# A change to a kernel

A Trainium2 kernel in raw Bass. Each change is traced through the code before it is run; then its result is given, and at the end why.

## The inputs

From the reference program:

~~~python
kernel_name = 'mk_gnn_ffn_d2_gnn_r8_9b8248'
~~~

The reference program's inputs, by name, type and shape:

~~~text
x: float32 [6250, 256]
src: int32 [100000]
dst: int32 [100000]
edge_attr_128: float32 [100000, 128]
L0_gnn_W: float32 [256, 8, 32]
L0_gnn_att_src: float32 [8, 32]
L0_gnn_att_dst: float32 [8, 32]
L0_gnn_bias: float32 [256]
L0_ffn_gamma: float32 [256]
L0_ffn_beta: float32 [256]
L0_ffn_Wr: float32 [256, 8]
L0_ffn_br: float32 [8]
L0_ffn_W1: float32 [8, 256, 512]
L0_ffn_b1: float32 [8, 512]
L0_ffn_W2: float32 [8, 512, 256]
L0_ffn_b2: float32 [8, 256]
L1_gnn_W_edge: float32 [128, 256]
L1_gnn_b_edge: float32 [256]
L1_gnn_W1: float32 [256, 256]
L1_gnn_b1: float32 [256]
L1_gnn_W2: float32 [256, 256]
L1_gnn_b2: float32 [256]
L1_gnn_eps: float32 []
L1_gnn_gamma: float32 [256]
L1_gnn_beta: float32 [256]
L1_ffn_router_w1: float32 [256, 128]
L1_ffn_router_b1: float32 [128]
L1_ffn_router_w2: float32 [128, 6]
L1_ffn_router_b2: float32 [6]
L1_ffn_expert_w1: float32 [6, 256, 256]
L1_ffn_expert_b1: float32 [6, 256]
L1_ffn_expert_w2: float32 [6, 256, 256]
L1_ffn_expert_b2: float32 [6, 256]
L1_ffn_expert_w3: float32 [6, 256, 256]
L1_ffn_expert_b3: float32 [6, 256]
~~~

## The kernel

This version passes the check below. Parts that the changes do not touch are left out, as marked.

~~~python
import concourse.bass as bass
from concourse import mybir
from contextlib import ExitStack
fp32 = mybir.dt.float32
bf16 = mybir.dt.bfloat16
i32 = mybir.dt.int32
i16 = mybir.dt.int16
u32 = mybir.dt.uint32
ALU = mybir.AluOpType
ACT = mybir.ActivationFunctionType
AX = mybir.AxisListType
P = 128
N = 6250
D = 256
KD = D // P
E = 100000
HEADS = 8
# ... lines 18 to 22 left out
NT = -(-N // P)
FULL_T = N // P
TAIL = N - FULL_T * P
CB = 8
EB = CB * P
NB = -(-E // EB)
NCH = NB * CB
LAST_E = E - (NB - 1) * EB
CQ = -(-NCH // P)
LAST_ROWS = NCH - (CQ - 1) * P
COUNT_AT, FURTHER_AT = 6, 12
BODIES_FIELD = 255
FIELD, FURTHER_FIELD = 63, (1 << 14) - 1
# ... lines 36 to 41 left out
EN = ET * P
PARTS = 3
# ... lines 44 to 49 stand in the diff
MSG = HEADS * HW
SC = 2 * CB
NS = NCH // SC
SLOTS = 4
PT = PARTS * 2 * HEADS
# ... lines 55 to 62 left out
def gather_semaphore(nc, mem, name):
    return mem.top.enter_context(nc.semaphore(name))
# ... lines 65 to 70 left out
    mem.used = []
def body_pairs(eng, mem, body):
    at = slice(body, body + 1) if isinstance(body, int) else bass.ds(body, 1)
    word = eng.value_load(mem.ranges[0:1, at])
    first = eng.snap((word & FIELD).with_bounds(min_val=0, max_val=NT - 1))
    count = eng.snap(((word >> COUNT_AT) & FIELD).with_bounds(min_val=1, max_val=NT))
# ... lines 77 to 84 stand in the diff
    out = []
    for word in words:
        first = eng.snap((word & FIELD).with_bounds(min_val=0, max_val=NT - 1))
        count = eng.snap(((word >> COUNT_AT) & FIELD).with_bounds(min_val=1, max_val=NT))
        further = eng.snap(((word >> FURTHER_AT) & FURTHER_FIELD).with_bounds(min_val=0, max_val=NB * (NT - 1)))
        out.append((first, count, further))
    return out
def phase_front(nc, mem, a):
    WN = MSG + HEADS
    XB, HB_ = 2, 2
    with ExitStack() as ctx:
        sb = lambda n, s, d=fp32: ctx.enter_context(nc.sbuf_tensor(f"fr_{n}", s, d))
        pb = lambda n, s: ctx.enter_context(nc.psum_tensor(f"fr_{n}", s, fp32))
        sem = lambda n: new_semaphore(nc, mem, ctx, f"fr_{n}")
# ... lines 99 to 106 left out
        any_falls, unsorted = sb("any_falls", [P, 1]), sb("unsorted", [1, 1])
        first_reset = sb("first_reset", [1, 1])
# ... lines 109 to 114 stand in the diff
        ends = sb("ends", [NS, 2, SC * P])
        any_end = sb("any_end", [NS, 2, SC])
# ... lines 117 to 132 left out
        made, zeroed, x_tail_in = sem("made"), sem("zeroed"), sem("x_tail_in")
        shortened = sem("shortened")
        x_in = [sem(f"x_in{n}") for n in range(NR)]
# ... lines 136 to 141 stand in the diff
        xs_ready, tr_done, xt_ready = sem("xs_ready"), sem("tr_done"), sem("xt_ready")
        h_done, h_taken, a_taken = sem("h_done"), sem("h_taken"), sem("a_taken")
        h_stored = [sem(f"h_stored{s}") for s in range(HB_)]
        block = ctx.enter_context(nc.Block(no_gpsimd_drain=True))
# ... lines 146 to 149 left out
        QUADS = [(of, q, min(4, CQ - q)) for of in range(2) for q in range(0, CQ, 4)]
# ... lines 151 to 176 left out
        def _(sp):
# ... lines 178 to 199 left out
            for w in range(2):
                sp.dma_start(mem.range_flat[w, :].rearrange("(q b) -> q b", b=BQ), mm_t[:, w, :]).then_inc(back, 16)
            sp.wait_ge(stored, 80)
            for w in range(2):
                sp.dma_start(ends[:, w, :], mem.reset_flat[w:w + NCH * P].rearrange("(k e) -> k e", k=NS)).then_inc(ends_in, 16)
# ... lines 205 to 210 stand in the diff
            sp.dma_start(mem.chain_flat[:, :], chain_rows[:, :, :, :].rearrange("k w h c -> k (w h c)")).then_inc(chain_out, 16)
            sp.dma_start(mem.flags_flat[:, :], flags[:, :]).then_inc(chain_out, 16)
# ... lines 213 to 220 left out
        def _(dve):
# ... lines 222 to 309 left out
            dve.wait_ge(tr, 1)
            for w, op in ((0, ALU.min), (1, ALU.max)):
# ... lines 312 to 320 stand in the diff
            norms(5)
            dve.wait_ge(ends_in, 32)
            v.tensor_reduce(any_end[:, :, :], ends[:, :, :].rearrange("k w (c e) -> k w c e", e=P), AX.X, ALU.min).then_inc(ends_step, 1)
            v.tensor_scalar(flags[:, 2:3], ends[:, 0, 0:1], 0.0, None, ALU.is_equal).then_inc(ends_step, 1)
# ... lines 325 to 335 left out
            for n, (of, q, nq) in enumerate(QUADS):
                w = min(nq * P, NCH - q * P)
                dve.wait_ge(tr, n + 2)
                v.tensor_copy((mem.src_idx, mem.dst_e)[of][:, q * P:q * P + w], ps_e[:, 0:w]).then_inc(ev, 1)
# ... lines 340 to 349 stand in the diff
            v.tensor_tensor_scan(so_far[:, :], counts[:, :], counts[:, :], 0.0, ALU.add, ALU.bypass).then_inc(step, 1)
            dve.wait_ge(step, 12)
            v.tensor_copy(packs[:, 1, :], plus_one[:, :]).then_inc(step, 1)
            v.tensor_tensor(packs[:, 2, :], so_far[:, :], counts[:, :], ALU.subtract).then_inc(step, 1)
            dve.wait_ge(step, 14)
            v.tensor_scalar(packs[:, 1, :], packs[:, 1, :], COUNT_AT, None, ALU.arith_shift_left).then_inc(step, 1)
            v.tensor_scalar(packs[:, 2, :], packs[:, 2, :], FURTHER_AT, None, ALU.arith_shift_left).then_inc(step, 1)
# ... lines 357 to 368 stand in the diff
            pe.wait_ge(made, 2)
# ... lines 370 to 475 left out
def tile_at(tensor, t, w=None):
    if isinstance(t, int):
        return tensor[:, t, :] if w is None else tensor[:, t, 0:w]
    ap = tensor[:, bass.ds(t, 1), :] if w is None else tensor[:, bass.ds(t, 1), 0:w]
    return ap.rearrange("p a f -> p (a f)")
# ... lines 481 to 487 stand in the diff
        do(2 * i + 1, 1, i)
    do(NB - 2, 0, NB // 2 - 1)
    do(NB - 1, 1, NB // 2 - 1)
def cols(tensor, at, n):
    return tensor[:, at:at + n] if isinstance(at, int) else tensor[:, bass.ds(at, n)]
# ... lines 493 to 500 left out
def phase_node_scores(nc, mem, msg, landed):
    with ExitStack() as ctx:
        sb = lambda n, s, d=fp32: ctx.enter_context(nc.sbuf_tensor(f"ns_{n}", s, d))
        sem = lambda n: new_semaphore(nc, mem, ctx, f"ns_{n}")
# ... lines 505 to 518 left out
        start, split, cleared = sem("start"), sem("split"), sem("cleared")
        ends_ready, ends_turned, ends_taken = sem("ends_ready"), sem("ends_turned"), sem("ends_taken")
        inside_ready, found, added = sem("inside_ready"), sem("found"), sem("added")
        spread_ready, turned, taken, step = sem("spread_ready"), sem("turned"), sem("taken"), sem("step")
# ... lines 523 to 531 left out
        def _(pool):
            for j in range(AHEAD):
# ... lines 534 to 549 stand in the diff
                    nc.vector.tensor_copy(ends[:, 1, :], cols(mem.dst_e, c, 1).to_broadcast([P, P])).then_inc(ends_ready, 1)
# ... lines 551 to 561 left out
                    nc.vector.tensor_copy(spread[:, :, :], a_src[:, :].unsqueeze(2).to_broadcast([P, HEADS, P]))\
# ... lines 563 to 570 stand in the diff
                        dve.wait_ge(step, q * STEPS + 1)
                        nc.vector.tensor_scalar(outside[:, :], inside[:, :], BIG, -BIG, ALU.mult, ALU.add).then_inc(step, 1)
# ... lines 573 to 585 left out
            nc.vector.scalar_tensor_tensor(limit, limit, NEG_SLOPE, limit, op0=ALU.mult, op1=ALU.max).then_inc(split, 1)
# ... lines 587 to 593 stand in the diff
                    nc.vector.tensor_tensor(rest[:, k, :, :], left, part, ALU.subtract).then_inc(split, 1)
# ... lines 595 to 597 left out
        def _(pe):
            def body(b):
# ... lines 600 to 614 left out
def phase_attention(nc, mem, acc, msg, landed):
    LEAD = 3
    with ExitStack() as ctx:
        sb = lambda n, s, d=fp32: ctx.enter_context(nc.sbuf_tensor(f"at_{n}", s, d))
        sem = lambda n: new_semaphore(nc, mem, ctx, f"at_{n}")
        member = [sb(f"member{k}", [P, CB, P]) for k in range(3)]
        first_t = sb("first_t", [P, 2, EB], bf16)
# ... lines 622 to 627 stand in the diff
        score, shift, above = sb("score", [P, HEADS, SC]), sb("shift", [P, HEADS, SC]), sb("above", [P, HEADS, SC])
# ... lines 629 to 631 left out
        early, fall, scale, scale_1 = (sb(n, [1, HEADS]) for n in ("early", "fall", "scale", "scale_1"))
        ps_a = ctx.enter_context(nc.psum_tensor("at_ps", [P, 3, 512], fp32))
        ps_s = ctx.enter_context(nc.psum_tensor("at_pss", [P, 2, 512], fp32))
        ps_t = ctx.enter_context(nc.psum_tensor("at_pst", [P, 512], fp32))
        ps_c = ctx.enter_context(nc.psum_tensor("at_psc", [P, 512], fp32))
        ps_r = ctx.enter_context(nc.psum_tensor("at_psr", [P, 512], fp32))
# ... lines 638 to 650 stand in the diff
        dst_in = [sem(f"dst_in{s}") for s in range(2)]
# ... lines 652 to 670 left out
        def has(n, k):
            return not isinstance(k, int) or k + n < NS
# ... lines 673 to 692 left out
        def _(pool):
            for k in range(NS):
                if k >= SLOTS:
                    pool.wait_ge(slot_read, k - SLOTS + 1)
                for j in range(AHEAD if k == 0 else 0, SC):
                    gather_rows(pool, mem, msg, landed, k, j)
# ... lines 699 to 727 stand in the diff
                                                  ps_s[:, p, 0:CB * PT].rearrange("p (c k h) -> p c h k", c=CB, k=PARTS),
# ... lines 729 to 773 left out
            def shift_scores(k, s, i):
# ... lines 775 to 778 left out
                nc.vector.tensor_tensor(shift[:, :, :], score[:, :, :], above[:, :, :], ALU.subtract).then_inc(shifted, 1)
# ... lines 780 to 789 stand in the diff
                nc.vector.tensor_tensor(part[:, :, 0:HD], part[:, :, 0:HD],
                                        part[:, :, HD:HW].to_broadcast([P, HC * HEADS, HD]), ALU.mult).then_inc(msg_done, 1)
            def rescale(k, pairs):
                first, _, further = pairs
                dve.wait_ge(scale_spread, k + 1)
                dve.wait_ge(first_out, 2 * k + 2)
                dve.wait_ge(more_out, further + 1)
# ... lines 797 to 814 stand in the diff
                dve.wait_ge(first_spread, 2 * k + 2)
                dve.wait_ge(more_spread, further + count)
# ... lines 817 to 825 left out
            def body(k, s, i):
                nxt = later(1, k, s, i)
# ... lines 828 to 844 stand in the diff
                rescale(k, pairs[0])
                weigh(k, s, 2)
                if has(1, k):
# ... lines 848 to 862 stand in the diff
            pe.wait_ge(made, 2)
            def spread_scores(k, pairs, free=None):
                pe.wait_ge(taken, k)
                if free is not None:
# ... lines 867 to 886 stand in the diff
                nc.tensor.transpose(turn, score[:, :, :].rearrange("p h c -> p (h c)"), mem.ident[:, :]).then_inc(turned, 1)
            def cross_chunks(k):
                pe.wait_ge(scanned, 4 * k + 2)
                nc.tensor.matmul(ps_c[0:1, 0:VW], run_f[:, P - 1:P], mem.perm[:, 0, :], start=True, stop=False, skip_group_check=True)
# ... lines 891 to 904 left out
            def spread_scale(k):
                pe.wait_ge(scale_ready, k + 1)
                pe.wait_ge(first_ready, 2 * k + 1)
                nc.tensor.matmul(ps_r[:, 0:HEADS], member[0][0:1, 0, :], scale_1[:, :], start=True, stop=True).then_inc(scale_spread, 1)
# ... lines 909 to 915 stand in the diff
                    pe.wait_ge(first_ready, 2 * k + p + 1)
                    pe.wait_ge(first_out, 2 * k + p + 1)
# ... lines 918 to 936 stand in the diff
            spread_scores(2, two_pairs(nc, pe, mem, 4))
# ... lines 938 to 940 left out
            def body(k, s, i):
# ... lines 942 to 945 left out
                pairs = two_pairs(nc, pe, mem, 2 * k)
                if has(1, k):
                    cross_chunks(k + 1)
                first_half(k, s, 0, 1)
                if has(1, k):
# ... lines 951 to 973 stand in the diff
            def scale_of(k):
                act.wait_ge(chained, CHAINED * k + 5)
                nc.scalar.activation(scale[:, :], fall[:, :], ACT.Exp).then_inc(scale_in, 1)
# ... lines 977 to 1005 stand in the diff
def phase_route(nc, mem, a, m, src):
    NE, BUFS = m.experts, 3
    with ExitStack() as ctx:
        sb = lambda n, s, d=fp32: ctx.enter_context(nc.sbuf_tensor(f"{m.name}r_{n}", s, d))
        pb = lambda n, s: ctx.enter_context(nc.psum_tensor(f"{m.name}r_{n}", s, fp32))
        sem = lambda n: new_semaphore(nc, mem, ctx, f"{m.name}r_{n}")
# ... lines 1012 to 1017 left out
        part = lambda n: sb(n, [P, RT, NE])
# ... lines 1019 to 1022 left out
        diff, ex, sums = sb("diff", [P, NT]), sb("ex", [P, NT]), sb("sums", [P, NT])
        pos = sb("pos", [P, NR, 2, RT], i32)
        before = sb("before", [P, P])
        chosen, so_far, keep = (sb(n, [P, NE, RT + 1]) for n in ("chosen", "so_far", "keep"))
        counts, groups_f, ends = sb("counts", [1, NE]), sb("groups_f", [1, NE]), sb("ends", [1, NE])
# ... lines 1028 to 1047 left out
        w_in, made, xs_ready, tr_done, xt_ready = sem("w_in"), sem("made"), sem("xs_ready"), sem("tr_done"), sem("xt_ready")
        rh_done, rh_ready, r_done, l_read = sem("rh_done"), sem("rh_ready"), sem("r_done"), sem("l_read")
        step, raised, softened, exp_in, exp_done = sem("step"), sem("raised"), sem("softened"), sem("exp_in"), sem("exp_done")
# ... lines 1051 to 1452 left out
        ins = nc.scalar.activation(xT[:, k, 0:w], ps_t[:, k, 0:w], ACT.Identity,
                                   bias=m.gb[:, 1, k:k + 1], scale=m.gb[:, 0, k:k + 1])
    return ins
def phase_experts(nc, mem, a, m):
    NE, LAYERS = m.experts, len(m.weights)
    HB, hiddens = m.HB, m.hiddens
    HPG = hiddens * HB
    with ExitStack() as ctx:
        sb = lambda n, s, d=fp32: ctx.enter_context(nc.sbuf_tensor(f"{m.name}e_{n}", s, d))
        pb = lambda n, s: ctx.enter_context(nc.psum_tensor(f"{m.name}e_{n}", s, fp32))
        sem = lambda n: new_semaphore(nc, mem, ctx, f"{m.name}e_{n}")
# ... lines 1464 to 1485 left out
        def groups(eng, do, start=None):
# ... lines 1487 to 1592 left out
def phase_combine(nc, mem, m, out=None):
# ... lines 1594 to 1598 left out
        sb = lambda n, s, d=fp32: ctx.enter_context(nc.sbuf_tensor(f"{m.name}c_{n}", s, d))
        sem = lambda n: new_semaphore(nc, mem, ctx, f"{m.name}c_{n}")
# ... lines 1601 to 1647 left out
        sb = lambda n, s: ctx.enter_context(nc.sbuf_tensor(f"cn_{n}", s, fp32))
        sem = lambda n: new_semaphore(nc, mem, ctx, f"cn_{n}")
# ... lines 1650 to 1755 left out
def sparse_moe(nc, mem, a, m, src, out=None):
    with ExitStack() as ctx:
        sb = lambda n, s, d=fp32: ctx.enter_context(nc.sbuf_tensor(f"{m.name}_{n}", s, d))
# ... lines 1759 to 1779 left out
def phase_edge_messages(nc, mem, a, acc):
    RING = 4
    with ExitStack() as ctx:
        sb = lambda n, s, d=fp32: ctx.enter_context(nc.sbuf_tensor(f"em_{n}", s, d))
        pb = lambda n, s: ctx.enter_context(nc.psum_tensor(f"em_{n}", s, fp32))
        sem = lambda n: new_semaphore(nc, mem, ctx, f"em_{n}")
        We = sb("We", [P, D])
        msg = sb("msg", [P, RING, CB, D])
        attr = sb("attr", [P, 2, CB, ED])
        attr_t = sb("attr_t", [P, 2, EB])
        member = [sb(f"member{k}", [P, CB, P]) for k in range(3)]
        ps_t = pb("pst", [P, 2, HC * P])
        ps_e = [pb(f"pse{s}", [P, HC, D]) for s in range(2)]
        ps_a = pb("psa", [P, 2, 512])
        cleared, w_in, part_in = sem("cleared"), sem("w_in"), sem("part_in")
        tr_done, at_ready, e_done = sem("tr_done"), sem("at_ready"), sem("e_done")
        add_done, relu_done = sem("add_done"), sem("relu_done")
        first_ready, more_ready = sem("first_ready"), sem("more_ready")
        summed, acc_done, slot_read = sem("summed"), sem("acc_done"), sem("slot_read")
# ... lines 1799 to 1801 left out
        def batches(eng, do):
            rounds = (NB - 3) // RING
            with eng.Fori(0, rounds) as i:
                for s in range(RING):
                    do(RING * i + s, s, i)
            for b in range(rounds * RING, NB):
                do(b, b % RING, b // RING)
        def is_further(r):
            return (r + (P // 2 - 2)) >> 6
# ... lines 1811 to 1828 left out
        def _(pool):
            for b in range(NB):
# ... lines 1831 to 1833 left out
                for j in range(CB):
                    c = b * CB + j
                    pool.indirect_dma_start(msg[:, s, j, :], None, mem.xn_table[:, :],
                                            bass.IndirectOffsetOnAxis(ap=mem.src_idx[:, c:c + 1].bitcast(u32), axis=0))\
                        .then_inc(landed[s], 16)
        @block.vector
        def _(dve):
# ... lines 1841 to 1854 stand in the diff
                    half = slice(h * HC, (h + 1) * HC)
# ... lines 1856 to 1880 stand in the diff
            pe.sem_inc(tr_done, 4)
            pe.sem_inc(e_done, 4)
            pe.sem_inc(summed, 1)
# ... lines 1884 to 1901 left out
            def products(bank, marks, s, b):
                for j in range(CB):
                    if bank == 0 and j % HC == 0:
                        pe.wait_ge(relu_done, 2 * b + (j // HC + 1))
                    ins = nc.tensor.matmul(ps_a[:, bank, 0:D], marks[:, j, :], msg[:, s, j, :], start=(j == 0), stop=(j == CB - 1))
                return ins
# ... lines 1908 to 1915 left out
            def body(b, s, i):
# ... lines 1917 to 1920 left out
                first, count, before, further = body_pairs(pe, mem, b)
# ... lines 1922 to 1949 left out
def hidden_of(acc, g, k, j=0, nt=None):
# ... lines 1951 to 1953 left out
def phase_node_hidden(nc, mem, a, acc, scale, shift):
    NQ = NG + 1
    with ExitStack() as ctx:
        sb = lambda n, s, d=fp32: ctx.enter_context(nc.sbuf_tensor(f"ml_{n}", s, d))
        pb = lambda n, s: ctx.enter_context(nc.psum_tensor(f"ml_{n}", s, fp32))
        sem = lambda n: new_semaphore(nc, mem, ctx, f"ml_{n}")
# ... lines 1960 to 1974 left out
        seen, step, rooted = sem("seen"), sem("step"), sem("rooted")
# ... lines 1976 to 2067 left out
        def _(act):
# ... lines 2069 to 2073 left out
            def first(g):
# ... lines 2075 to 2096 left out
def build(nc, a, out):
    mem = Mem()
    mem.NBP = CQ * BQ
    top = ExitStack()
    with top:
        sb = lambda n, s, d=fp32: top.enter_context(nc.sbuf_tensor(n, s, d))
        mem.x_sorted = nc.dram_tensor("x_sorted", [8 * REGION, XW], fp32, kind="Internal").ap()
        mem.y_table = nc.dram_tensor("y_table", [2 * NT * P + 2 * GN, D], fp32, kind="Internal").ap()
        mem.tick = top.enter_context(nc.semaphore("tick"))
        mem.used, mem.top = [], top
        dr = lambda n, s, d=fp32: nc.dram_tensor(n, s, d, kind="Internal").ap()
        mem.dst_flat, mem.reset_flat = dr("dst_flat", [NCH * P], i16), dr("reset_flat", [NCH * P + 1])
        mem.chain_flat, mem.flags_flat = dr("chain_flat", [NS, 2 * P]), dr("flags_flat", [NS, 3])
        mem.range_flat = dr("range_flat", [2, mem.NBP], i32)
        mem.h_table, mem.xn_table = dr("h_table", [NT * P, MSG]), dr("xn_table", [NT * P, D])
        mem.ident = sb("ident", [P, P])
        mem.perm = sb("perm", [P, 2, VW])
        mem.flags = sb("flags", [1, NS, 3])
        mem.iota_row = sb("iota_row", [P, P])
        mem.node_id = sb("node_id", [P, NT])
        mem.neg_base = sb("neg_base", [P, NT])
# ... lines 2118 to 2133 stand in the diff
            msg = mem.room[:, :].rearrange("p (s c f) -> p s c f", s=SLOTS, c=SC)
            landed = [gather_semaphore(nc, mem, "at_landed" + str(s)) for s in range(SLOTS)]
            phase_node_scores(nc, mem, msg, landed)
# ... lines 2137 to 2183 left out
~~~

## The check

Each version is built for the chip and then run in the instruction-level simulator with its race detector on. The run must end, and the outputs must be finite and agree with the reference within bounds. A version can fail by a data race, a semaphore race, a deadlock, NaN or inf, wrong values, a read of memory that it has not written, or a refusal by the build. The simulator fills memory that was never written with NaN and refuses most reads of bytes that still belong to an earlier tile.

## Change 1, to the kernel above

~~~diff
--- before.py
+++ after.py
@@ -44,6 +44,7 @@
 EN_BITS = EN.bit_length() - 1
 RT = 7
 NR = NT // RT
+NA = NT + 1
 XW = D + 2
 REGION = NT * P + GN
 HW = HD + 1
@@ -77,8 +78,6 @@
     further = eng.snap(((word >> FURTHER_AT) & FURTHER_FIELD).with_bounds(min_val=0, max_val=NB * (NT - 1)))
     before = eng.snap(further + body)
     return first, count, before, further
-def pairs_loop(eng, mem, body):
-    return body_pairs(eng, mem, body)[0:3]
 def two_pairs(nc, eng, mem, body):
     at = slice(body, body + 2) if isinstance(body, int) else bass.ds(body, 2)
     _, words = nc.values_load_multi_w_load_instructions(mem.ranges[0:1, at], engines=[eng.engine])
@@ -109,6 +108,10 @@
         row_min, row_max = sb("row_min", [P, CQ]), sb("row_max", [P, CQ])
         mm = sb("mm", [CQ, 2, BQ])
         mm_i, mm_t = sb("mm_i", [CQ, 2, BQ], i32), sb("mm_t", [CQ, 2, BQ], i32)
+        base_i, turn_i, past_i = (sb(n, [P, mem.NBP], i32) for n in ("base_i", "turn_i", "past_i"))
+        base_f, turn_f, past_f = (sb(n, [P, mem.NBP]) for n in ("base_f", "turn_f", "past_f"))
+        rel_i, low_i, dst_i = (sb(n, [P, NCH], i32) for n in ("rel_i", "low_i", "dst_i"))
+        first_f = sb("first_f", [1, mem.NBP], i32)
         flat, flat_f = sb("flat", [1, 2, mem.NBP], i32), sb("flat_f", [1, 2, mem.NBP])
         counts, plus_one, so_far = (sb(n, [1, mem.NBP]) for n in ("counts", "plus_one", "so_far"))
         packs = sb("packs", [1, 3, mem.NBP], i32)
@@ -136,6 +139,7 @@
         filled, loaded, step, next_step = sem("filled"), sem("loaded"), sem("step"), sem("next_step")
         tr, tr_falls, ev = sem("tr"), sem("tr_falls"), sem("ev")
         stored, back, ends_in, ends_step = sem("stored"), sem("back"), sem("ends_in"), sem("ends_step")
+        windowed = sem("windowed")
         chain_out, flags_in = sem("chain_out"), sem("flags_in")
         w_in, prods, w_ready = sem("w_in"), sem("prods"), sem("w_ready")
         line, var_ready, rooted, normed = sem("line"), sem("var_ready"), sem("rooted"), sem("normed")
@@ -205,6 +209,7 @@
             store(2)
             sp.wait_ge(back, 32)
             sp.dma_start(flat[:, :, :], mem.range_flat[:, :].unsqueeze(0)).then_inc(back, 16)
+            sp.dma_start(base_i[:, :], mem.range_flat[0, :].partition_broadcast(P)).then_inc(back, 16)
             store(3)
             store(4)
             sp.wait_ge(ends_step, 9)
@@ -312,9 +317,10 @@
                 ins = v.tensor_reduce(mm[:, w, :], ps_m[0:CQ, w, :].rearrange("q (b c) -> q b c", c=CB), AX.X, op)
             ins.then_inc(ev, 1)
             dve.wait_ge(ev, 1)
-            v.tensor_copy(mm_i[:, :, :], mm[:, :, :]).then_inc(step, 1)
+            v.tensor_copy(mm_t[:, 0, :], mm[:, 0, :])
+            v.tensor_tensor(mm_i[:, 1, :], mm[:, 1, :], mm[:, 0, :], ALU.subtract).then_inc(step, 1)
             dve.wait_ge(step, 7)
-            v.tensor_scalar(mm_t[:, :, :], mm_i[:, :, :], 7, None, ALU.arith_shift_right).then_inc(step, 1)
+            v.tensor_scalar(mm_t[:, 1, :], mm_i[:, 1, :], 7, None, ALU.arith_shift_right).then_inc(step, 1)
             v.tensor_scalar(in_order[:, :], unsorted[:, :], -1.0, 1.0, ALU.mult, ALU.add).then_inc(next_step, 1)
             take(2)
             rows(5)
@@ -340,10 +346,31 @@
                 if n == 0:
                     norms(6)
                     take(4)
-            dve.wait_ge(back, 48)
-            v.tensor_copy(flat_f[:, :, :], flat[:, :, :]).then_inc(step, 1)
-            dve.wait_ge(step, 9)
-            v.tensor_tensor(counts[:, :], flat_f[:, 1, :], flat_f[:, 0, :], ALU.subtract).then_inc(step, 1)
+            dve.wait_ge(back, 64)
+            p_col = mem.node_id[:, 0:1]
+            batches = lambda t: t[:, :].rearrange("p (b c) -> p b c", c=CB)
+            v.tensor_copy(base_f[:, :], base_i[:, :]).then_inc(windowed, 1)
+            v.tensor_scalar(past_i[:, :], base_i[:, :], P - 1, None, ALU.bitwise_and).then_inc(windowed, 1)
+            v.tensor_copy(dst_i[:, :], mem.dst_e[:, :]).then_inc(windowed, 1)
+            v.tensor_copy(counts[:, :], flat[:, 1, :]).then_inc(step, 1)
+            v.tensor_scalar(first_f[:, :], flat[:, 0, :], 7, None, ALU.arith_shift_right).then_inc(step, 1)
+            dve.wait_ge(windowed, 3)
+            v.tensor_tensor(batches(rel_i), batches(mem.dst_e), base_f[:, 0:NB].unsqueeze(2).to_broadcast([P, NB, CB]),
+                            ALU.subtract).then_inc(windowed, 1)
+            v.tensor_scalar(turn_i[:, :], base_f[:, :], -1.0, p_col, ALU.mult, ALU.add).then_inc(windowed, 1)
+            v.tensor_copy(past_f[:, :], past_i[:, :]).then_inc(windowed, 1)
+            v.tensor_scalar(dst_i[:, :], dst_i[:, :], P - 1, None, ALU.bitwise_and).then_inc(windowed, 1)
+            dve.wait_ge(windowed, 7)
+            v.tensor_scalar(turn_i[:, :], turn_i[:, :], P - 1, None, ALU.bitwise_and).then_inc(windowed, 1)
+            v.tensor_scalar(low_i[:, :], rel_i[:, :], P - 1, None, ALU.bitwise_and).then_inc(windowed, 1)
+            v.tensor_scalar(mem.in_next[:, :], past_f[:, 0:NB], p_col, None, ALU.is_gt).then_inc(windowed, 1)
+            v.tensor_scalar(mem.in_first[:, :], past_f[:, 0:NB], p_col, None, ALU.is_le).then_inc(windowed, 1)
+            dve.wait_ge(windowed, 11)
+            v.tensor_copy(turn_f[:, :], turn_i[:, :]).then_inc(windowed, 1)
+            v.tensor_tensor(rel_i[:, :], rel_i[:, :], low_i[:, :], ALU.subtract).then_inc(windowed, 1)
+            dve.wait_ge(windowed, 13)
+            v.tensor_tensor(mem.node_of[:, :], turn_f[:, 0:NB], base_f[:, 0:NB], ALU.add).then_inc(windowed, 1)
+            v.tensor_tensor(mem.key_e[:, :], rel_i[:, :], dst_i[:, :], ALU.add).then_inc(windowed, 1)
             dve.wait_ge(step, 10)
             v.tensor_scalar(plus_one[:, :], counts[:, :], 1.0, None, ALU.add).then_inc(step, 1)
             dve.wait_ge(step, 11)
@@ -357,12 +384,13 @@
             dve.wait_ge(step, 16)
             v.tensor_tensor(packs[:, 0, :], packs[:, 1, :], packs[:, 2, :], ALU.bitwise_or).then_inc(step, 1)
             dve.wait_ge(step, 17)
-            v.tensor_tensor(mem.ranges[:, :], packs[:, 0, :], flat[:, 0, :], ALU.bitwise_or).then_inc(step, 1)
+            v.tensor_tensor(mem.ranges[:, :], packs[:, 0, :], first_f[:, :], ALU.bitwise_or).then_inc(step, 1)
             dve.wait_ge(flags_in, 16)
             v.tensor_scalar(mem.flags[:, :, 2], mem.flags[:, :, 2], in_order[:, 0:1], None, ALU.mult).then_inc(ends_step, 1)
             for n in range(5, NR):
                 take(n)
             dve.wait_ge(step, 18)
+            dve.wait_ge(windowed, 15)
             dve.wait_ge(ends_step, 10)
         @block.tensor
         def _(pe):
@@ -481,7 +509,7 @@
 def col(tensor, t):
     return tensor[:, t:t + 1] if isinstance(t, int) else tensor[:, bass.ds(t, 1)]
 def tile_of(first, r):
-    return (first + r).with_bounds(min_val=0, max_val=NT - 1)
+    return (first + r).with_bounds(min_val=0, max_val=NA - 1)
 def bodies(eng, do):
     with eng.Fori(0, NB // 2 - 1) as i:
         do(2 * i, 0, i)
@@ -534,16 +562,17 @@
                 gather_rows(pool, mem, msg, landed, 0, j)
         @block.scalar
         def _(act):
-            for t in range(0, NT, RT):
-                nc.scalar.activation(mem.acc[:, t:t + RT, :].rearrange("p t f -> p (t f)"),
-                                     mem.zeros[:, 0:1].to_broadcast([P, RT * MSG]), ACT.Copy).then_inc(cleared, 1)
-            act.wait_ge(cleared, NR)
+            for t in range(0, NA, RT):
+                n = min(RT, NA - t)
+                nc.scalar.activation(mem.acc[:, t:t + n, :].rearrange("p t f -> p (t f)"),
+                                     mem.zeros[:, 0:1].to_broadcast([P, n * MSG]), ACT.Copy).then_inc(cleared, 1)
+            act.wait_ge(cleared, NR + 1)
         @block.vector
         def _(dve):
             nc.vector.memset(best_src[:, :, :], -BIG).then_inc(start, 1)
-            dve.wait_ge(start, 1)
+            nc.vector.memset(mem.parts[:, NT, :], 0.0).then_inc(start, 1)
+            dve.wait_ge(start, 2)
             def body(b):
-                first, count, before = pairs_loop(dve, mem, b)
                 for j in range(CB):
                     c = b * CB + j
                     nc.vector.tensor_copy(ends[:, 0, :], cols(mem.src_idx, c, 1).to_broadcast([P, P])).then_inc(ends_ready, 1)
@@ -563,8 +592,8 @@
                         .then_inc(spread_ready, 1)
                     dve.wait_ge(turned, c + 1)
                     nc.vector.tensor_copy(rows[:, :, :].rearrange("p r e -> p (r e)"), ps[:, :]).then_inc(taken, 1)
-                    with dve.Fori(0, count) as r:
-                        q, t = before * CB + count * j + r, tile_of(first, r)
+                    with dve.Fori(0, NT) as t:
+                        q = c * NT + t
                         dve.wait_ge(taken, c + 1)
                         nc.vector.tensor_scalar(inside[:, :], end_rows[:, 1, :], col(mem.node_id, t), None,
                                                 ALU.is_equal).then_inc(step, 1)
@@ -587,7 +616,7 @@
             dve.wait_ge(split, 3)
             left = both[:, :, :]
             for k in range(PARTS):
-                part = mem.parts[:, :, k * 2 * HEADS:(k + 1) * 2 * HEADS]
+                part = mem.parts[:, 0:NT, k * 2 * HEADS:(k + 1) * 2 * HEADS]
                 nc.vector.tensor_copy(part, left).then_inc(split, 1)
                 dve.wait_ge(split, 2 * k + 4)
                 if k < PARTS - 1:
@@ -622,6 +651,8 @@
         more_t = sb("more_t", [P, EB], bf16)
         dst_row = sb("dst_row", [P, 2, EB], i16)
         zeros = sb("zeros", [P, P], bf16)
+        first_parts = sb("first_parts", [P, 2, 2, PT], bf16)
+        more_parts = sb("more_parts", [P, 2, PT], bf16)
         resets = sb("resets", [P, 2, 2, P])
         chain_reset = sb("chain_reset", [1, 2, 2 * P])
         of_dst = sb("of_dst", [P, 2, SC, 2 * HEADS])
@@ -638,13 +669,13 @@
         made, taken = sem("made"), sem("taken")
         first_marked, first_spread = sem("first_marked"), sem("first_spread")
         more_marked, more_spread = sem("more_marked"), sem("more_spread")
+        first_cut, more_cut = sem("first_cut"), sem("more_cut")
         scored, turned, scanned, crossed = sem("scored"), sem("turned"), sem("scanned"), sem("crossed")
         chained, carried, carry_in, turned_back = sem("chained"), sem("carried"), sem("carry_in"), sem("turned_back")
         shifted, weighted, msg_done = sem("shifted"), sem("weighted"), sem("msg_done")
         scale_in, scale_ready, scale_spread, rescaled = sem("scale_in"), sem("scale_ready"), sem("scale_spread"), sem("rescaled")
-        first_ready, first_read, first_summed, first_out = \
-            sem("first_ready"), sem("first_read"), sem("first_summed"), sem("first_out")
-        more_ready, more_read, more_summed, more_out = sem("more_ready"), sem("more_read"), sem("more_summed"), sem("more_out")
+        first_ready, first_summed, first_out = sem("first_ready"), sem("first_summed"), sem("first_out")
+        more_ready, more_summed, more_out = sem("more_ready"), sem("more_summed"), sem("more_out")
         slot_read = sem("slot_read")
         reset_in = [sem(f"reset_in{s}") for s in range(2)]
         chain_in = [sem(f"chain_in{s}") for s in range(2)]
@@ -699,29 +730,30 @@
         @block.vector
         def _(dve):
             dve.sem_inc(more_spread, 1)
-            dve.sem_inc(first_read, 2)
-            dve.sem_inc(more_read, 1)
+            dve.sem_inc(first_summed, 2)
+            dve.sem_inc(first_out, 2)
+            dve.sem_inc(more_out, 1)
             nc.vector.memset(zeros[:, :], 0.0).then_inc(made, 1)
             nc.vector.memset(bound[:, :, :], -BIG).then_inc(made, 1)
             dve.wait_ge(made, 2)
-            def mark(dst, b, t):
+            def mark(dst, b, r):
                 return nc.vector.scalar_tensor_tensor(dst[:, :, :], mem.iota_row[:, :].unsqueeze(1).to_broadcast([P, CB, P]),
-                                                      col(mem.neg_base, t),
-                                                      cols(mem.dst_e, b * CB, CB).unsqueeze(2).to_broadcast([P, CB, P]),
+                                                      col(mem.neg_base, r),
+                                                      cols(mem.key_e, b * CB, CB).unsqueeze(2).to_broadcast([P, CB, P]),
                                                       op0=ALU.subtract, op1=ALU.is_equal)
-            def mark_t(k, p, first):
+            def mark_t(k, p):
                 dve.wait_ge(dst_in[p], 16 * k + 16)
                 if not isinstance(k, int) or k > 0:
                     dve.wait_ge(first_spread, 2 * k + (p - 1))
-                nc.vector.tensor_scalar(first_t[:, p, :], dst_row[:, p, :], col(mem.node_id, first), None,
+                nc.vector.tensor_scalar(first_t[:, p, :], dst_row[:, p, :], col(mem.node_of, 2 * k + p), None,
                                         ALU.is_equal).then_inc(first_marked, 1)
-            def mark_more_t(p, pair):
-                first, count, further = pair
+            def mark_more_t(k, p, pair):
+                _, count, further = pair
                 with dve.If(count > 1):
                     with dve.Fori(1, count) as r:
                         dve.wait_ge(more_spread, further + r)
-                        nc.vector.tensor_scalar(more_t[:, :], dst_row[:, p, :],
-                                                col(mem.node_id, tile_of(first, r)), None, ALU.is_equal).then_inc(more_marked, 1)
+                        nc.vector.tensor_scalar(more_t[:, :], dst_row[:, p, :], col(mem.neg_base, r), col(mem.node_of, 2 * k + p),
+                                                ALU.add, ALU.is_equal).then_inc(more_marked, 1)
             def take_spread(k, s):
                 for p in range(2):
                     ins = nc.vector.tensor_reduce(of_dst[:, s % 2, p * CB:(p + 1) * CB, :],
@@ -780,10 +812,23 @@
             def scale_less_one(k):
                 dve.wait_ge(scale_in, k + 1)
                 nc.vector.tensor_scalar(scale_1[:, :], scale[:, :], 1.0, None, ALU.subtract).then_inc(scale_ready, 1)
-            def mark_first(k, p, first):
+            def mark_first(k, p):
                 b = 2 * k + p
-                dve.wait_ge(first_read, b + 1)
-                mark(member[p], b, first).then_inc(first_ready, 1)
+                dve.wait_ge(first_summed, b + 1)
+                mark(member[p], b, 0).then_inc(first_ready, 1)
+            def add_rows(bank, k, p, t):
+                b = 2 * k + p
+                nc.vector.scalar_tensor_tensor(tile_at(acc, t), ps_a[:, bank, 0:MSG], col(mem.in_first, b), tile_at(acc, t),
+                                               op0=ALU.mult, op1=ALU.add)
+                after = (t + 1).with_bounds(min_val=0, max_val=NA - 1)
+                return nc.vector.scalar_tensor_tensor(tile_at(acc, after), ps_a[:, bank, 0:MSG], col(mem.in_next, b),
+                                                      tile_at(acc, after), op0=ALU.mult, op1=ALU.add)
+            def add_first(k, p, pairs):
+                dve.wait_ge(first_out, 2 * k + p + 2)
+                dve.wait_ge(first_summed, 2 * k + p + 3)
+                if p == 0:
+                    dve.wait_ge(rescaled, k + 1)
+                add_rows(p, k, p, pairs[0]).then_inc(first_out, 1)
             def weigh(k, s, quarter):
                 dve.wait_ge(weighted, k + 1)
                 part = msg[:, s, quarter * HC:(quarter + 1) * HC, :].rearrange("p c (h w) -> p (c h) w", w=HW)
@@ -797,18 +842,21 @@
                 of_tile = tile_at(acc, first).rearrange("p (h w) -> p h w", w=HW)
                 nc.vector.scalar_tensor_tensor(of_tile, ps_r[:, 0:HEADS].unsqueeze(2).to_broadcast([P, HEADS, HW]), 1.0, of_tile,
                                                op0=ALU.add, op1=ALU.mult).then_inc(rescaled, 1)
-            def mark_further(k, p, pairs):
+            def further_windows(k, p, pairs):
                 first, count, further = pairs
                 with dve.If(count > 1):
                     with dve.Fori(1, count) as r:
-                        dve.wait_ge(more_read, further + r)
-                        mark(member[2], 2 * k + p, tile_of(first, r)).then_inc(more_ready, 1)
+                        dve.wait_ge(first_out, 2 * k + 4)
+                        dve.wait_ge(more_out, further + r)
+                        mark(member[2], 2 * k + p, r).then_inc(more_ready, 1)
+                        dve.wait_ge(more_summed, further + r)
+                        add_rows(2, k, p, tile_of(first, r)).then_inc(more_out, 1)
             def mark_step(k):
                 pairs = two_pairs(nc, dve, mem, 2 * k)
                 for p in range(2):
-                    mark_t(k, p, pairs[p][0])
+                    mark_t(k, p)
                 for p in range(2):
-                    mark_more_t(p, pairs[p])
+                    mark_more_t(k, p, pairs[p])
                 return pairs[1]
             for k in range(2):
                 _, count, further = mark_step(k)
@@ -828,17 +876,17 @@
                 pairs = two_pairs(nc, dve, mem, 2 * k)
                 if has(1, k):
                     scores(*nxt)
-                mark_first(k, 0, pairs[0][0])
+                mark_first(k, 0)
                 weigh(k, s, 0)
                 if has(1, k):
                     scan_chunks(*nxt)
                 if has(2, k):
                     take_spread(k + 2, (s + 2) % SLOTS)
-                mark_first(k, 1, pairs[1][0])
+                mark_first(k, 1)
                 weigh(k, s, 1)
                 if has(LEAD, k):
                     ahead = two_pairs(nc, dve, mem, 2 * k + 2 * LEAD)
-                    mark_t(k + LEAD, 0, ahead[0][0])
+                    mark_t(k + LEAD, 0)
                 if has(1, k):
                     scan_step(*nxt)
                     carry_over(*nxt)
@@ -848,15 +896,17 @@
                     scan_edges(*nxt)
                 weigh(k, s, 3)
                 if has(LEAD, k):
-                    mark_t(k + LEAD, 1, ahead[1][0])
+                    mark_t(k + LEAD, 1)
                 if has(1, k):
                     shift_scores(*nxt)
                     scale_less_one(k + 1)
-                mark_further(k, 0, pairs[0])
-                mark_further(k, 1, pairs[1])
+                add_first(k, 0, pairs[0])
+                add_first(k, 1, pairs[1])
+                further_windows(k, 0, pairs[0])
+                further_windows(k, 1, pairs[1])
                 if has(LEAD, k):
-                    mark_more_t(0, ahead[0])
-                    mark_more_t(1, ahead[1])
+                    mark_more_t(k + LEAD, 0, ahead[0])
+                    mark_more_t(k + LEAD, 1, ahead[1])
             steps(dve, body)
         @block.tensor
         def _(pe):
@@ -867,20 +917,24 @@
                     nc.tensor.matmul(ps_s[:, 0, 0:HEADS], zeros[:, :], zeros[:, 0:HEADS],
                                      start=True, stop=True, skip_group_check=True).then_inc(free, 1)
                 for p in range(2):
+                    pe.wait_ge(first_cut, 2 * k + (p + 1))
                     pe.wait_ge(first_marked, 2 * k + (p + 1))
                     for j in range(CB):
-                        ins = nc.tensor.matmul(ps_s[:, p, j * PT:(j + 1) * PT], first_t[:, p, j * P:(j + 1) * P],
-                                               tile_at(mem.parts, pairs[p][0]), start=(j == 0), stop=True, skip_group_check=True)
+                        for w in range(2):
+                            ins = nc.tensor.matmul(ps_s[:, p, j * PT:(j + 1) * PT], first_t[:, p, j * P:(j + 1) * P],
+                                                   first_parts[:, p, w, :], start=(j == 0 and w == 0), stop=True,
+                                                   skip_group_check=True)
                     ins.then_inc(first_spread, 1)
                 for p in range(2):
-                    first, count, further = pairs[p]
+                    _, count, further = pairs[p]
                     with pe.If(count > 1):
                         with pe.Fori(1, count) as r:
+                            pe.wait_ge(more_cut, further + r)
                             pe.wait_ge(more_marked, further + r)
                             for j in range(CB):
-                                ins = nc.tensor.matmul(ps_s[:, p, j * PT:(j + 1) * PT], more_t[:, j * P:(j + 1) * P],
-                                                       tile_at(mem.parts, tile_of(first, r)), start=False, stop=True,
-                                                       skip_group_check=True)
+                                for w in range(2):
+                                    ins = nc.tensor.matmul(ps_s[:, p, j * PT:(j + 1) * PT], more_t[:, j * P:(j + 1) * P],
+                                                           more_parts[:, w, :], start=False, stop=True, skip_group_check=True)
                             ins.then_inc(more_spread, 1)
             def turn_scores(k):
                 pe.wait_ge(scored, 2 * k + 2)
@@ -909,7 +963,7 @@
             def products(which, k, s, p, half):
                 for j in range(half * HC, (half + 1) * HC):
                     c = p * CB + j
-                    ins = nc.tensor.matmul(ps_a[:, which, 0:MSG], member[which][:, j, :], msg[:, s, c, :], start=(j == 0), stop=False)
+                    ins = nc.tensor.matmul(ps_a[:, which, 0:MSG], member[which][:, j, :], msg[:, s, c, :], start=(j == 0), stop=(j == CB - 1))
                 return ins
             def first_half(k, s, p, half):
                 if half == 0:
@@ -918,19 +972,14 @@
                 pe.wait_ge(msg_done, 4 * k + 2 * p + half + 1)
                 ins = products(p, k, s, p, half)
                 if half == 1:
-                    ins.then_inc(first_read, 1)
-            def add_so_far(which, t):
-                return nc.tensor.matmul(ps_a[:, which, 0:MSG], mem.ident[:, :], tile_at(acc, t), start=False, stop=True)
-            def further_tiles(k, s, p, pairs):
-                first, count, further = pairs
+                    ins.then_inc(first_summed, 1)
+            def further_windows(k, s, p, pairs):
+                _, count, further = pairs
                 with pe.If(count > 1):
                     with pe.Fori(1, count) as r:
                         pe.wait_ge(more_ready, further + r)
-                        pe.wait_ge(more_out, further + r)
                         products(2, k, s, p, 0)
-                        products(2, k, s, p, 1).then_inc(more_read, 1)
-                        pe.wait_ge(first_out, 2 * k + 4)
-                        add_so_far(2, tile_of(first, r)).then_inc(more_summed, 1)
+                        products(2, k, s, p, 1).then_inc(more_summed, 1)
             for k in range(2):
                 spread_scores(k, two_pairs(nc, pe, mem, 2 * k))
             turn_scores(0)
@@ -951,23 +1000,34 @@
                     carry_columns(k + 1)
                 if has(LEAD, k):
                     ahead = two_pairs(nc, pe, mem, 2 * k + 2 * LEAD)
-                pe.wait_ge(rescaled, k + 1)
-                add_so_far(0, pairs[0][0]).then_inc(first_summed, 1)
                 first_half(k, s, 1, 0)
                 if has(1, k):
                     turn_max(k + 1)
                 first_half(k, s, 1, 1)
-                pe.wait_ge(first_out, 2 * k + 3)
-                add_so_far(1, pairs[1][0]).then_inc(first_summed, 1)
-                further_tiles(k, s, 0, pairs[0])
-                further_tiles(k, s, 1, pairs[1])
+                further_windows(k, s, 0, pairs[0])
+                further_windows(k, s, 1, pairs[1])
                 if has(LEAD, k):
                     spread_scores(k + LEAD, ahead, slot_read)
             steps(pe, body)
         @block.scalar
         def _(act):
-            act.sem_inc(first_out, 2)
-            act.sem_inc(more_out, 1)
+            def cut(out, tile, k, p):
+                b = 2 * k + p
+                nc.scalar.activation(out[:, 0, :], tile_at(mem.parts, tile), ACT.Copy, scale=col(mem.in_first, b))
+                return nc.scalar.activation(out[:, 1, :], tile_at(mem.parts, (tile + 1).with_bounds(min_val=0, max_val=NA - 1)),
+                                            ACT.Copy, scale=col(mem.in_next, b))
+            def cut_first(k, pairs):
+                for p in range(2):
+                    if not isinstance(k, int) or k > 0:
+                        act.wait_ge(first_spread, 2 * k + (p - 1))
+                    cut(first_parts[:, p, :, :], pairs[p][0], k, p).then_inc(first_cut, 1)
+            def cut_further(k, pairs):
+                for p in range(2):
+                    first, count, further = pairs[p]
+                    with act.If(count > 1):
+                        with act.Fori(1, count) as r:
+                            act.wait_ge(more_spread, further + r)
+                            cut(more_parts, tile_of(first, r), k, p).then_inc(more_cut, 1)
             def take_carry(k):
                 act.wait_ge(carried, k + 1)
                 nc.scalar.activation(carry_col[:, :], ps_t[:, 2 * P:2 * P + 2], ACT.Copy).then_inc(carry_in, 1)
@@ -977,29 +1037,25 @@
             def weights(k, s):
                 act.wait_ge(shifted, 2 * k + 2)
                 nc.scalar.activation(weight_col(s), shift[:, :, :], ACT.Exp).then_inc(weighted, 1)
-            def copy_first(k, p, t):
-                act.wait_ge(first_summed, 2 * k + p + 1)
-                nc.scalar.activation(tile_at(acc, t), ps_a[:, p, 0:MSG], ACT.Copy).then_inc(first_out, 1)
-            def copy_further(k, pairs):
-                first, count, further = pairs
-                with act.If(count > 1):
-                    with act.Fori(1, count) as r:
-                        act.wait_ge(more_summed, further + r)
-                        nc.scalar.activation(tile_at(acc, tile_of(first, r)), ps_a[:, 2, 0:MSG], ACT.Copy).then_inc(more_out, 1)
+            for k in range(LEAD):
+                pairs = two_pairs(nc, act, mem, 2 * k)
+                cut_first(k, pairs)
+                cut_further(k, pairs)
             take_carry(0)
             scale_of(0)
             weights(0, 0)
             def body(k, s, i):
-                pairs = two_pairs(nc, act, mem, 2 * k)
+                if has(LEAD, k):
+                    ahead = two_pairs(nc, act, mem, 2 * k + 2 * LEAD)
                 if has(1, k):
                     take_carry(k + 1)
                     scale_of(k + 1)
-                copy_first(k, 0, pairs[0][0])
+                if has(LEAD, k):
+                    cut_first(k + LEAD, ahead)
                 if has(1, k):
                     weights(k + 1, (s + 1) % SLOTS)
-                copy_first(k, 1, pairs[1][0])
-                copy_further(k, pairs[0])
-                copy_further(k, pairs[1])
+                if has(LEAD, k):
+                    cut_further(k + LEAD, ahead)
             steps(act, body)
 class Moe:
     pass
@@ -1841,14 +1897,13 @@
             dve.sem_inc(acc_done, 1)
             nc.vector.memset(acc[:, :, 0:D], 0.0).then_inc(cleared, 1)
             dve.wait_ge(cleared, 1)
-            def mark(dst, b, t):
+            def mark(dst, b, r):
                 return nc.vector.scalar_tensor_tensor(dst[:, :, :], mem.iota_row[:, :].unsqueeze(1).to_broadcast([P, CB, P]),
-                                                      col(mem.neg_base, t),
-                                                      cols(mem.dst_e, b * CB, CB).unsqueeze(2).to_broadcast([P, CB, P]),
+                                                      col(mem.neg_base, r),
+                                                      cols(mem.key_e, b * CB, CB).unsqueeze(2).to_broadcast([P, CB, P]),
                                                       op0=ALU.subtract, op1=ALU.is_equal)
             def mark_first(b, s):
-                first, _, _ = pairs_loop(dve, mem, b)
-                mark(member[s % 2], b, first).then_inc(first_ready, 1)
+                mark(member[s % 2], b, 0).then_inc(first_ready, 1)
             def add(b, s, i):
                 dve.wait_ge(landed[s], 16 * CB * (i + 1))
                 for h in range(2):
@@ -1856,25 +1911,28 @@
                     dve.wait_ge(e_done, 2 * b + (h + 5))
                     nc.vector.tensor_tensor(msg[:, s, half, :], ps_e[h][:, :, :], msg[:, s, half, :], ALU.add)\
                         .then_inc(add_done, 1)
-            def accumulate(q, t, bank):
+            def accumulate(q, b, t, bank):
                 dve.wait_ge(acc_done, q + 1)
                 dve.wait_ge(summed, q + 2)
-                nc.vector.tensor_tensor(tile_at(acc, t, D), ps_a[:, bass.ds(bank, 1), 0:D].rearrange("p a f -> p (a f)"),
-                                        tile_at(acc, t, D), ALU.add).then_inc(acc_done, 1)
-            first, _, _ = pairs_loop(dve, mem, 0)
-            mark(member[0], 0, first).then_inc(first_ready, 1)
+                sums = ps_a[:, bass.ds(bank, 1), 0:D].rearrange("p a f -> p (a f)")
+                after = (t + 1).with_bounds(min_val=0, max_val=NA - 1)
+                nc.vector.scalar_tensor_tensor(tile_at(acc, t, D), sums, col(mem.in_first, b), tile_at(acc, t, D),
+                                               op0=ALU.mult, op1=ALU.add)
+                nc.vector.scalar_tensor_tensor(tile_at(acc, after, D), sums, col(mem.in_next, b), tile_at(acc, after, D),
+                                               op0=ALU.mult, op1=ALU.add).then_inc(acc_done, 1)
+            mark_first(0, 0)
             add(0, 0, 0)
             def body(b, s, i):
                 first, count, before, further = body_pairs(dve, mem, b)
                 with dve.If(count > 1):
                     with dve.Fori(1, count) as r:
                         dve.wait_ge(summed, before + r + is_further(r))
-                        mark(member[2], b, tile_of(first, r)).then_inc(more_ready, 1)
-                        accumulate(before + (r - 1), tile_of(first, r - 1), is_further(r).with_bounds(min_val=0, max_val=1))
+                        mark(member[2], b, r).then_inc(more_ready, 1)
+                        accumulate(before + (r - 1), b, tile_of(first, r - 1), is_further(r).with_bounds(min_val=0, max_val=1))
                 if last_plus(1, b):
                     add(b + 1, (s + 1) % RING, i + (s + 1) // RING)
                     mark_first(b + 1, s + 1)
-                accumulate(before + (count - 1), tile_of(first, count - 1), is_further(count).with_bounds(min_val=0, max_val=1))
+                accumulate(before + (count - 1), b, tile_of(first, count - 1), is_further(count).with_bounds(min_val=0, max_val=1))
             batches(dve, body)
         @block.tensor
         def _(pe):
@@ -2118,16 +2176,17 @@
         mem.ones = sb("ones", [P, P])
         mem.zeros = sb("zeros", [P, P])
         mem.src_idx = sb("src_idx", [P, NCH], i32)
-        mem.dst_e = sb("dst_e", [P, NCH])
+        mem.dst_e, mem.key_e = sb("dst_e", [P, NCH]), sb("key_e", [P, NCH])
+        mem.node_of, mem.in_first, mem.in_next = sb("node_of", [P, NB]), sb("in_first", [P, NB]), sb("in_next", [P, NB])
         mem.general_steps = sb("general_steps", [1, 1], i32)
         mem.ranges = sb("ranges", [1, mem.NBP], i32)
         mem.mean, mem.rstd = sb("mean", [P, NT]), sb("rstd", [P, NT])
         mem.room = sb("room", [P, SLOTS * SC * MSG])
         mem.X = mem.room[:, 0:NT * D].rearrange("p (t f) -> p t f", f=D)
         mem.spare = mem.room[:, NT * D:]
-        acc = mem.acc = sb("acc", [P, NT, MSG])
+        acc = mem.acc = sb("acc", [P, NA, MSG])
         with ExitStack() as inner:
-            mem.parts = inner.enter_context(nc.sbuf_tensor("parts", [P, NT, PT], bf16))
+            mem.parts = inner.enter_context(nc.sbuf_tensor("parts", [P, NA, PT], bf16))
             early = inner.enter_context(ExitStack())
             mem.a_node = early.enter_context(nc.sbuf_tensor("a_node", [P, NT, 2 * HEADS], fp32))
             phase_front(nc, mem, a)
~~~

### Trace

1. Hunks in order.
 - Constants: `NA = NT + 1` = 50. `pairs_loop` is removed.
 - phase_front: new SBUF tensors; semaphore `windowed`; a second load on `back`; `mm_t`/`mm_i` recast as base and span; a block building `node_of`, `in_first`, `in_next`, `key_e`; `ranges` ORs `first_f`.
 - `tile_of` bound becomes NA-1.
 - Node scores: clear loop over NA, memset of `parts[:, NT, :]`, Fori over all NT tiles.
 - Attention: `first_parts`/`more_parts` cut by ScalarE, `first_cut`/`more_cut`, `first_read`/`more_read` removed, sums added into `acc` by VectorE.
 - Edge messages: two masked adds.
 - build: `key_e`, masks, larger `acc` and `parts`.

2. Base and span. `v.tensor_copy(mm_t[:, 0, :], mm[:, 0, :])` has no increment, but the next subtract has one: step 7, then the shift raises 8, as before. The stored pair is (min, (max-min)>>7). Later `counts` copies the span (step 9) and `first_f` shifts the min (step 10); `wait_ge(step, 10)` precedes `plus_one`. Counts 11 to 18 are unchanged. Closed.

3. `back`. Two range stores give 32, `flat` gives 48, `base_i` gives 64. Both loads follow `sp.wait_ge(back, 32)`, and VectorE waits for 64, the full sum. The Trainium skill's DMA page says only the full increment means landed; 64 is the full value. Closed.

4. Who writes `mem.dst_e` before the new reads? The QUADS loop: CQ = 7, so quads are (0,0,4), (0,4,3), (1,0,4), (1,4,3). For n = 2 and 3 the line `v.tensor_copy((mem.src_idx, mem.dst_e)[of][:, q * P:q * P + w], ps_e[:, 0:w]).then_inc(ev, 1)` writes dst_e columns 0:512 and 512:784. With one earlier increment, `ev` reaches 5 at n = 3.

5. After that loop, VectorE executes `dve.wait_ge(back, 64)`, the `base_f` copy, the `past_i` mask, then `v.tensor_copy(dst_i[:, :], mem.dst_e[:, :])`. Does any wait cover ev = 5? The only printed VectorE wait on `ev` is `dve.wait_ge(ev, 1)`, before the loop. `tr` n+2 = 5 precedes the last copy and so can at most cover n = 2. `back` comes from SyncE after `store(2)` and `wait_ge(back, 32)`; the range stores follow the early `mm_t`, and no printed line ties them to the last quad. The body of `store` is left out. The printed loop is contiguous in numbering up to the diff's lines, and `norms(6)` and `take(4)`, whose bodies are left out, run at n = 0, so no VectorE wait is hidden behind the last copy.

6. Does same-engine order close it? The Trainium skill's VectorE page says the pipeline drain does not make a same-engine read-after-write safe and that a semaphore is the ordering; it also measures that one intervening op removes the staleness on silicon. Here two ops intervene, but neither is waited on before `dst_i` reads. The detector works by ordering, and the rest of this kernel waits between dependent VectorE pairs within a phase (`step`, `split`, `made`, `start`). Columns 512:784 are written by n = 3 and read by `dst_i` with no wait: an unordered pair on every schedule. The later `rel_i` read comes after `windowed` 3, which orders it behind in-order completions.

7. Rest of the window block. `windowed` counts: 3, then four to 7, four to 11, two to 13, two to 15; waits 3, 7, 11, 13, 15 match. `node_of` = base + ((p-base)&127); `key_e` = (rel & ~127) + (dst & 127). For base 200, dst 330: rel 130, key 128 + 74 = 202, matched by window r = 1 at lane 74; tile 1+1 = 2 or the next by mask. past = 72, 74 >= 72 picks tile 2, and node 330 is in tile 2. Values are right.

8. Node scores. `range(0, 50, 7)` makes 8 trips, the last of 1 tile; `act.wait_ge(cleared, NR + 1)` = 8. `start` reaches 2. q = c*NT + t runs contiguously: trip c=0,t=0 waits 1, c=1,t=0 is q=49. TensorE's lines there are left out.

9. Attention bank reuse. `first_summed` starts at 2: `mark_first` waits b+1, meaning batch b-2 was summed; `add_first` waits b+3, its own sum. `first_out` starts at 2 and TensorE waits b+1 before rewriting bank p, which means add b-2 is done. Batch 0: 1 of 2; batch 2: 3, after the first add. Bank 2: mark r waits more_out further+r, so the prior add is done before `more_ready` frees TensorE. Closed.

10. `add_rows` writes tile t, then t+1. First tile at most 48, after at most 49 = NA-1. Consecutive adds share tiles, and `wait_ge(first_out, 2k+p+2)` orders p = 1 behind p = 0; `further_windows` waits 2k+4; `rescale` waits 2k+2 and more_out further+1. Ordered.

11. Cuts. `cut_first` waits first_spread 2k+p-1, so batch b-2 has read the slot; k = 1, p = 0 waits 1. `cut_further` waits more_spread further+r with initial 1. TensorE waits `more_cut` further+r. In the prologue ScalarE cuts k = 0..2 before `take_carry(0)`, and TensorE reaches `spread_scores(2)` right after `turn_scores(0)`, so no cycle is seen. bf16 operands and [P,1] scales are legal.

12. Edge messages: `accumulate` waits `acc_done` q+1 before its pair, and the second add carries the increment; tiles are disjoint within a pair. Space: about 4.3 KiB of persistent key and masks, 1.1 KiB of acc and 12.5 KiB of front scratch; the full total cannot be formed because declarations are left out.

13. The waits, values and bank reuse elsewhere hold. The one open place is step 5: the last `dst_e` copy against the `dst_i` read, with no `ev` wait. It is met in the first phase on every schedule, so the likeliest end is a data race reported in SBUF on `dst_e`. The remaining doubt is how strictly same-engine order is judged.

Verdict before the run: it fails with a data race (chance of passing: 21 in 100).

### Result

The version failed with a data race.

~~~text
RaceCondition: Single-core race (core 0)
READ(dst_e) without proper synchronization with prior op WRITE(dst_e) which is DVE instruction #172, but this READ is only synchronized with DVE instructions through #171.
Prior Instruction I-363 : DVE TensorCopy wait:S[fr_tr]>=5 out=[dt.float32@dst_e_set+512:[[784, 128], [1, 272]]] in=[dt.float32@fr_pse_set:[[512, 128], [1, 272]]]  update:S[fr_ev]++1
Current Instruction I-367 : DVE TensorCopy out=[dt.int32@fr_dst_i_set:[[784, 128], [1, 784]]] in=[dt.float32@dst_e_set:[[784, 128], [1, 784]]]  update:S[fr_windowed]++1
~~~

## Trying a fix

Step 5 found this fault. I-363, DVE #172, is its n = 3 dst_e copy, columns 512:784, waiting for fr_tr 5. I-367 is the added dst_i read, covered only through #171. A wait for that copy's own fr_ev increment, the fifth by step 4, would order the read.

~~~diff
--- before.py
+++ after.py
@@ -348,4 +348,5 @@
                     take(4)
             dve.wait_ge(back, 64)
+            dve.wait_ge(ev, 5)
             p_col = mem.node_id[:, 0:1]
             batches = lambda t: t[:, :].rearrange("p (b c) -> p b c", c=CB)
~~~

The wait counts the min/max increment and four quad copies, so both dst_i and rel_i read finished dst_e columns. VectorE itself raises all five before waiting, so no cycle arises. If a left-out line also raised ev, 5 would be too low; the message's tr numbering makes that unlikely. The patch takes no space. The larger risk is a later fault the first one hid, in the ScalarE prologue cuts, the two-tile adds or the masks. Chance of passing: 72 in 100.

The patched version failed with a data race.

~~~text
RaceCondition: Single-core race (core 0)
READ(node_id) without proper synchronization with prior op WRITE(node_id) which is Pool instruction #15, but this READ is only synchronized with Pool instructions through #7.
Prior Instruction I-64 :  PL Iota out=[dt.float32@node_id_set:[[49, 128], [1, 49]]] pattern=[[128, 49]] base=0 channel_multiplier=1  update:S[fr_made]++1
Current Instruction I-373 : DVE TensorScalarPtr out=[dt.int32@fr_turn_i_set:[[112, 128], [1, 112]]] in=[dt.float32@fr_base_f_set:[[112, 128], [1, 112]], -1, dt.float32@node_id_set:[[49, 128], [1, 1]]] op0=AluOpType.mult reverse0=False op1=AluOpType.add reverse1=False apply_transpose=False is_tensor_scalar_addr=False is_scalar_tensor_tensor=False is_tensor_tensor_scan=False negate_second_output=False  update:S[fr_windowed]++1
~~~

### A second try, on top of the first

The first fault is gone: the run passes I-367 and stops at I-373, one that it hid. I-64 is Pool #15, the Iota that fills node_id and raises fr_made; I-373 is the added turn_i operation, which reads p_col and is ordered only through Pool #7. The change set this off with `p_col = mem.node_id[:, 0:1]`; in_next and in_first read p_col too. The fr_made count that covers #15 stands in left-out lines, and a guessed count could race or hang. A repair must supply lane numbers already ordered. mem.ident likely is, since TensorE waits made 2 and VectorE waits tr. Its scan along row p is 1 from column p on; the sum is 128-p, and 128 minus it is p. Columns of key_e, unused until the last step, hold this. Three windowed increments come first, so waits 3, 7, 11, 13, 15 become 6, 10, 14, 16, 18.

~~~diff
--- before.py
+++ after.py
@@ -349,5 +349,10 @@
             dve.wait_ge(back, 64)
             dve.wait_ge(ev, 5)
-            p_col = mem.node_id[:, 0:1]
+            v.tensor_tensor_scan(mem.key_e[:, 0:P], mem.ident[:, :], mem.ident[:, :], 0.0, ALU.add, ALU.bypass).then_inc(windowed, 1)
+            dve.wait_ge(windowed, 1)
+            v.tensor_reduce(mem.key_e[:, P:P + 1], mem.key_e[:, 0:P], AX.X, ALU.add).then_inc(windowed, 1)
+            dve.wait_ge(windowed, 2)
+            p_col = mem.key_e[:, P + 1:P + 2]
+            v.tensor_scalar(p_col, mem.key_e[:, P:P + 1], -1.0, float(P), ALU.mult, ALU.add).then_inc(windowed, 1)
             batches = lambda t: t[:, :].rearrange("p (b c) -> p b c", c=CB)
             v.tensor_copy(base_f[:, :], base_i[:, :]).then_inc(windowed, 1)
@@ -356,5 +361,5 @@
             v.tensor_copy(counts[:, :], flat[:, 1, :]).then_inc(step, 1)
             v.tensor_scalar(first_f[:, :], flat[:, 0, :], 7, None, ALU.arith_shift_right).then_inc(step, 1)
-            dve.wait_ge(windowed, 3)
+            dve.wait_ge(windowed, 6)
             v.tensor_tensor(batches(rel_i), batches(mem.dst_e), base_f[:, 0:NB].unsqueeze(2).to_broadcast([P, NB, CB]),
                             ALU.subtract).then_inc(windowed, 1)
@@ -362,13 +367,13 @@
             v.tensor_copy(past_f[:, :], past_i[:, :]).then_inc(windowed, 1)
             v.tensor_scalar(dst_i[:, :], dst_i[:, :], P - 1, None, ALU.bitwise_and).then_inc(windowed, 1)
-            dve.wait_ge(windowed, 7)
+            dve.wait_ge(windowed, 10)
             v.tensor_scalar(turn_i[:, :], turn_i[:, :], P - 1, None, ALU.bitwise_and).then_inc(windowed, 1)
             v.tensor_scalar(low_i[:, :], rel_i[:, :], P - 1, None, ALU.bitwise_and).then_inc(windowed, 1)
             v.tensor_scalar(mem.in_next[:, :], past_f[:, 0:NB], p_col, None, ALU.is_gt).then_inc(windowed, 1)
             v.tensor_scalar(mem.in_first[:, :], past_f[:, 0:NB], p_col, None, ALU.is_le).then_inc(windowed, 1)
-            dve.wait_ge(windowed, 11)
+            dve.wait_ge(windowed, 14)
             v.tensor_copy(turn_f[:, :], turn_i[:, :]).then_inc(windowed, 1)
             v.tensor_tensor(rel_i[:, :], rel_i[:, :], low_i[:, :], ALU.subtract).then_inc(windowed, 1)
-            dve.wait_ge(windowed, 13)
+            dve.wait_ge(windowed, 16)
             v.tensor_tensor(mem.node_of[:, :], turn_f[:, 0:NB], base_f[:, 0:NB], ALU.add).then_inc(windowed, 1)
             v.tensor_tensor(mem.key_e[:, :], rel_i[:, :], dst_i[:, :], ALU.add).then_inc(windowed, 1)
@@ -392,5 +397,5 @@
                 take(n)
             dve.wait_ge(step, 18)
-            dve.wait_ge(windowed, 15)
+            dve.wait_ge(windowed, 18)
             dve.wait_ge(ends_step, 10)
         @block.tensor
~~~

Every reader of p_col waits for windowed 6 or more, after its third increment, and key_e is overwritten only after windowed 16, past the last reader. No tile or semaphore is added. The new risk is mem.ident: if its writer comes after Pool #7, the same kind of race returns. Exact small integers keep the lane numbers right. A still later fault in the attention cuts, the two masked adds or the left-out lines remains possible. Chance of passing: 68 in 100.

The patched version passed the check.

The run confirms that the `ev` wait and the lane numbers taken from `mem.ident` remove both races in the simulator; it was not run on a chip. The patch cures both faults and keeps the change. It adds three dependent VectorE operations before the window block. The second try says that a repair must supply lane numbers already ordered; that is too strict, because a wait that reaches the Iota's `fr_made` increment would also order the read of `node_id`, though its count stands in left-out lines. Both tries guessed at left-out lines, for the fifth `ev` increment and the writer of `mem.ident`; for the race check the first try's run, which got past the `dst_i` read, bears out the first, and the pass the second. No run tested the `mem.ident` lines without the `ev` wait.

## Why change 1 failed

The deciding rule is the simulator's, shown by its first message: VectorE program order alone does not order a read behind a VectorE write. In the passing kernel the printed `phase_front` lines have no VectorE read of `dst_e`, so the last quad's copy had no such reader there.

The second race has the cross-engine form of the rule. Engines run unsynchronized, so a scalar operand too must be ordered behind its writer; here a wait that reaches the Iota's `fr_made` increment, directly or through another engine, would do it. The printed `phase_front` lines of the passing kernel have no VectorE read of `node_id` either.

On a chip harm from the first race is unlikely (not run): the Trainium skill's VectorE page calls such a same-engine read unsafe without a semaphore, yet measured that one intervening op removes the staleness, and two intervene.

The trace in hindsight. Steps 4 to 6 decided the first failure and hold: the last quad gives `ev` 5, and no wait covers it before `dst_i` reads.

Step 13 is false in "The one open place is step 5" and in "The waits, values and bank reuse elsewhere hold" as to the waits: the run after the first try found a second open place, a read of `node_id` with no wait that reaches its writer. Step 7 used `p_col` for the values without asking who writes `node_id` before it is read; its writer stands in left-out lines.

Step 12 is false in "about 4.3 KiB" and "12.5 KiB": 3,136 + 1,176 = 4,312 bytes is 4.21 KiB, and the front scratch, taking `BQ` as 16, is 12,544 bytes, 12.25 KiB. Its "1.1 KiB of acc" is false too: taking `HD` as 32, the added tile is 264 fp32 columns, 1,056 bytes, 1.03 KiB. None of these affects the verdict.

Step 5 leaned on the left-out `store`. The passing run of the patched version settles the doubts about space and about deadlock over the cuts in the simulator.

To carry over. When a change adds a VectorE read of a tensor that VectorE itself filled, find an explicit drain between them, or a wait that reaches, directly or through another engine, the last fill's own increment or that of a later VectorE compute instruction; a wait that reaches only earlier instructions, or program order alone, does not count for the checker. Ask the same of each operand that another engine filled, scalar operands included: find the wait that reaches its writer.
